# Reworked order of the closing loads on the sync queue of a two-layer GIN kernel with residual layernorm

A Trainium2 kernel in raw Bass, reviewed for correctness before it was run.

## The reference

~~~python
import numpy as np
import jax
import jax.numpy as jnp
def _softmax(x, axis=-1):
    return jax.nn.softmax(x, axis=axis)
def _gelu(x):
    return jax.nn.gelu(x, approximate=True)
def _silu(x):
    return jax.nn.silu(x)
def _sigmoid(x):
    return jax.nn.sigmoid(x)
def _layernorm(x, axis=-1, eps=1e-05):
    m = jnp.mean(x, axis=axis, keepdims=True)
    v = jnp.var(x, axis=axis, keepdims=True)
    return (x - m) / jnp.sqrt(v + eps)
def _scatter_add(tgt, idx, src, axis=0):
    return tgt.at[idx].add(src)
def _segment_sum(src, seg, n):
    return jax.ops.segment_sum(src, seg, n)
kernel_name = 'mk_gnn_resnorm_d1_gnn_r8_228e2d'
def setup_inputs(seed: int=0):
    np.random.seed(seed)
    _w = jnp.asarray
    def _rec_inputs():
        import jax
        import jax.numpy as jnp
        _gk = jax.random.key(seed)
        x = -0.0002117 + 1 * jax.random.normal(jax.random.fold_in(_gk, 1), (12500, 256), jnp.float32)
        src = jax.random.randint(jax.random.fold_in(_gk, 2), (200000,), 0, 12500, jnp.int32)
        dst = jax.random.randint(jax.random.fold_in(_gk, 3), (200000,), 0, 12500, jnp.int32)
        _o = jnp.argsort(dst, stable=True)
        src = src[_o]
        dst = dst[_o]
        return (x, src, dst)
    x, src, dst = _rec_inputs()
    def _L0_gnn_setup():
        import jax, jax.numpy as jnp
        import numpy as np
        N_NODES = 12500
        N_EDGES = 200000
        NFEAT, NHID, NCLASS = (256, 512, 256)
        def _init_params(key):
            ks = jax.random.split(key, 8)
            s = 0.02
            p = {'W1a': jax.random.normal(ks[0], (NFEAT, NHID), jnp.float32) * s, 'b1a': jnp.zeros((NHID,), jnp.float32), 'W1b': jax.random.normal(ks[1], (NHID, NHID), jnp.float32) * s, 'b1b': jnp.zeros((NHID,), jnp.float32), 'W2a': jax.random.normal(ks[2], (NHID, NHID), jnp.float32) * s, 'b2a': jnp.zeros((NHID,), jnp.float32), 'W2b': jax.random.normal(ks[3], (NHID, NCLASS), jnp.float32) * s, 'b2b': jnp.zeros((NCLASS,), jnp.float32), 'eps1': jnp.zeros((), jnp.float32), 'eps2': jnp.zeros((), jnp.float32)}
            return p
        def _gin_agg(h, src, dst, eps, n_nodes):
            agg = jax.ops.segment_sum(h[src], dst, num_segments=n_nodes)
            return (1.0 + eps) * h + agg
        key = jax.random.key(seed)
        kx, ke, kp = jax.random.split(key, 3)
        x = jax.random.normal(kx, (N_NODES, NFEAT), jnp.float32)
        edge_index = jax.random.randint(ke, (2, N_EDGES), 0, N_NODES, jnp.int64)
        inp = {'x': x, 'edge_index': edge_index}
        inp.update(_init_params(kp))
        return inp
    _L0_gnn_all = _L0_gnn_setup()
    _L0_gnn_in = {k: v for k, v in _L0_gnn_all.items() if k in ('W1a', 'b1a', 'W1b', 'b1b', 'W2a', 'b2a', 'W2b', 'b2b', 'eps1', 'eps2')}
    del _L0_gnn_all
    return {'x': x, 'src': src, 'dst': dst, 'L0_gnn_W1a': _L0_gnn_in['W1a'], 'L0_gnn_b1a': _L0_gnn_in['b1a'], 'L0_gnn_W1b': _L0_gnn_in['W1b'], 'L0_gnn_b1b': _L0_gnn_in['b1b'], 'L0_gnn_W2a': _L0_gnn_in['W2a'], 'L0_gnn_b2a': _L0_gnn_in['b2a'], 'L0_gnn_W2b': _L0_gnn_in['W2b'], 'L0_gnn_b2b': _L0_gnn_in['b2b'], 'L0_gnn_eps1': _L0_gnn_in['eps1'], 'L0_gnn_eps2': _L0_gnn_in['eps2']}
def reference(x, src, dst, L0_gnn_W1a, L0_gnn_b1a, L0_gnn_W1b, L0_gnn_b1b, L0_gnn_W2a, L0_gnn_b2a, L0_gnn_W2b, L0_gnn_b2b, L0_gnn_eps1, L0_gnn_eps2):
    import jax
    import jax.numpy as jnp
    def _L0_gnn_ref(x, edge_index, W1a, b1a, W1b, b1b, W2a, b2a, W2b, b2b, eps1, eps2):
        import jax, jax.numpy as jnp
        import numpy as np
        N_NODES = 12500
        N_EDGES = 200000
        NFEAT, NHID, NCLASS = (256, 512, 256)
        def _init_params(key):
            ks = jax.random.split(key, 8)
            s = 0.02
            p = {'W1a': jax.random.normal(ks[0], (NFEAT, NHID), jnp.float32) * s, 'b1a': jnp.zeros((NHID,), jnp.float32), 'W1b': jax.random.normal(ks[1], (NHID, NHID), jnp.float32) * s, 'b1b': jnp.zeros((NHID,), jnp.float32), 'W2a': jax.random.normal(ks[2], (NHID, NHID), jnp.float32) * s, 'b2a': jnp.zeros((NHID,), jnp.float32), 'W2b': jax.random.normal(ks[3], (NHID, NCLASS), jnp.float32) * s, 'b2b': jnp.zeros((NCLASS,), jnp.float32), 'eps1': jnp.zeros((), jnp.float32), 'eps2': jnp.zeros((), jnp.float32)}
            return p
        def _gin_agg(h, src, dst, eps, n_nodes):
            agg = jax.ops.segment_sum(h[src], dst, num_segments=n_nodes)
            return (1.0 + eps) * h + agg
        src, dst = (edge_index[0], edge_index[1])
        n = x.shape[0]
        h = _gin_agg(x, src, dst, eps1, n)
        h = jax.nn.relu(h @ W1a + b1a)
        h = jax.nn.relu(h @ W1b + b1b)
        h = _gin_agg(h, src, dst, eps2, n)
        h = jax.nn.relu(h @ W2a + b2a)
        out = h @ W2b + b2b
        return out
    edge_index = jnp.stack([src, dst])
    x = _layernorm(x + _L0_gnn_ref(x, edge_index, L0_gnn_W1a, L0_gnn_b1a, L0_gnn_W1b, L0_gnn_b1b, L0_gnn_W2a, L0_gnn_b2a, L0_gnn_W2b, L0_gnn_b2b, L0_gnn_eps1, L0_gnn_eps2), axis=-1)
    return x
_drawn_inputs = setup_inputs
def setup_inputs(seed=0):
    import zlib
    import numpy as np
    out = dict(_drawn_inputs(seed))
    spreads = {'L0_gnn_b1a': (0.0, 0.291),
     'L0_gnn_b1b': (0.0, 0.1),
     'L0_gnn_b2a': (0.0, 0.282),
     'L0_gnn_b2b': (0.0, 0.1)}
    factors = {}
    for name, (base, spread) in spreads.items():
        noise = np.random.default_rng([zlib.crc32(name.encode()), seed]).standard_normal(out[name].shape)
        drawn = base * np.exp(spread * noise) if base else spread * noise
        out[name] = jnp.asarray(drawn.astype(out[name].dtype))
    for name, factor in factors.items():
        out[name] = (out[name] * factor).astype(out[name].dtype)
    return out
~~~

## The kernel before

This version deadlocked:

~~~text
DeadlockException: Deadlock detected!
simulate(): machine quiescent with 19 timeline(s) still parked — deadlock:
  core 0 I-2178: parked on DeviceAcquire { device: Engine { engine: PE, component: WAIT_STAGE }, role: OTHER, parts: DeviceParts { mask: 65535, mode: 0 } }
  core 0 I-2178: parked on SemWait { wait: SyncWait { sync_type: semaphore, id: 164, ant_name: Some("zt_done"), wait_mode: sem_ge_imm, wait_value: Some(197), wait_reg: None }, receive_overhead_ns: 29 }
  core 0 I-2179: parked on DeviceAcquire { device: Engine { engine: PE, component: WAIT_STAGE }, role: OTHER, parts: DeviceParts { mask: 65535, mode: 0 } }
  core 0 I-2180: parked on DeviceAcquire { device: Engine { engine: PE, component: WAIT_STAGE }, role: OTHER, parts: DeviceParts { mask: 65535, mode: 0 } }
  core 0 I-2181: parked on DeviceAcquire { device: Engine { engine: PE, component: WAIT_STAGE }, role: OTHER, parts: DeviceParts { mask: 65535, mode: 0 } }
  core 0 I-2183: parked on DeviceAcquire { device: Engine { engine: PE, component: WAIT_STAGE }, role: OTHER, parts: DeviceParts { mask: 65535, mode: 0 } }
  core 0 I-2355: parked on SemWait { wait: SyncWait { sync_type: semaphore, id: 170, ant_name: Some("var_ready"), wait_mode: sem_ge_reg, wait_value: None, wait_reg: Some("Activation_tmp_2352") }, receive_overhead_ns: 8 }
  core 0 I-2357: parked on DeviceAcquire { device: Engine { engine: Activation, component: WAIT_STAGE }, role: OTHER, parts: DeviceParts { mask: 65535, mode: 0 } }
[cut]
~~~

~~~python
import concourse.bass as bass
from concourse import mybir
from contextlib import ExitStack
F32 = mybir.dt.float32
I32 = mybir.dt.int32
ALU = mybir.AluOpType
ACT = mybir.ActivationFunctionType
AX_X = mybir.AxisListType.X
N_NODES, N_EDGES = 12500, 200000
F_IN, F_HID, F_OUT = 256, 512, 256
P = 128
NODES_W = 125
WINS = 4
ROUNDS = N_NODES // (NODES_W * WINS)
N_WIN = ROUNDS * WINS
NODES_R = NODES_W * WINS
TILES = 17
ROOM = TILES * P
GROUPS = [(0, 4), (4, 8), (8, 12), (12, TILES)]
NG = len(GROUPS)
RING = 2 * TILES
PAD_NODE = 1 << 23
SAMPLE = 500
N_SAMP = N_EDGES // SAMPLE
N_BND = N_WIN + 1
SORT_P = 125
SORT_F = N_EDGES // SORT_P
GEN_E = 125
GEN_TILES = N_EDGES // GEN_E
KA = [F_IN // P, F_HID // P]
MB = F_HID // P
F_TAB = [F_IN, F_HID]
F_RES = [F_HID, F_OUT]
LN_EPS = 1e-5
def build(nc, x, src, dst, w1a, b1a, w1b, b1b, w2a, b2a, w2b, b2b, eps1, eps2, out):
    ctx = ExitStack()
    with ctx:
        def sb(name, shape, dt=F32):
            return ctx.enter_context(nc.sbuf_tensor(name, shape, dt))
        def sem(name):
            return ctx.enter_context(nc.semaphore(name))
        def scratch(name, shape, dt=F32):
            return nc.dram_tensor(name, shape, dt, kind="Internal").ap()
        hidden = scratch("hidden", [N_NODES, F_HID])
        src_pad = scratch("src_pad", [N_EDGES + ROOM], I32)
        dst_pad = scratch("dst_pad", [N_EDGES + ROOM], I32)
        samples_dram = scratch("samples_dram", [N_SAMP], I32)
        base_table = [scratch("base_table1", [N_NODES, F_IN]), scratch("base_table2", [N_NODES, F_HID])]
        table = [x, hidden]
        result = [hidden, out]
        rows = sb("rows", [P, RING, F_HID])
        onehot = sb("onehot", [P, 2, TILES, NODES_W])
        src_idx = sb("src_idx", [P, WINS, TILES], I32)
        dst_idx = sb("dst_idx", [P, WINS, TILES], I32)
        node_ids = sb("node_ids", [P, NODES_W])
        own = sb("own", [NODES_W, WINS, F_HID])
        z = sb("z", [NODES_W, WINS, F_HID])
        zT = sb("zT", [P, MB, NODES_R])
        aT = sb("aT", [P, MB, NODES_R])
        staged = sb("staged", [NODES_W, WINS, F_HID])
        resid = sb("resid", [NODES_W, WINS, F_OUT])
        wa = [sb("wa1", [P, KA[0], F_HID]), sb("wa2", [P, KA[1], F_HID])]
        wb = [sb("wb1", [P, MB, F_HID]), sb("wb2", [P, MB, F_OUT])]
        ba = [sb("ba1", [P, MB]), sb("ba2", [P, MB])]
        bb = [sb("bb1", [NODES_W, F_HID]), sb("bb2", [NODES_W, F_OUT])]
        ident = sb("ident", [P, P])
        ones = sb("ones", [P, P])
        eps = sb("eps", [NODES_W, 2])
        own_scale = sb("own_scale", [NODES_W, 2])
        gen_scale = sb("gen_scale", [NODES_W, 2])
        stats = sb("stats", [NODES_W, 6])
        meanvar = sb("meanvar", [NODES_W, WINS, 2])
        var_eps, std, rstd, shift = (sb(n, [NODES_W, WINS]) for n in ("var_eps", "std", "rstd", "shift"))
        pad_src = sb("pad_src", [P, TILES], I32)
        pad_dst = sb("pad_dst", [P, TILES], I32)
        bound_i = sb("bound_i", [N_BND, 1], I32)
        bound = sb("bound", [N_BND, 1])
        sample = sb("sample", [N_BND, N_SAMP], I32)
        below = sb("below", [N_BND, SAMPLE])
        block_i = sb("block_i", [N_BND, 1], I32)
        block = sb("block", [N_BND, 1])
        count = sb("count", [N_BND, 2])
        within = sb("within", [N_BND, SAMPLE], I32)
        first = sb("first", [N_BND, 1])
        unsorted = sb("unsorted", [SORT_P, 1])
        first_row = sb("first_row", [1, N_BND])
        run_len = sb("run_len", [1, N_WIN])
        flags = sb("flags", [1, 8])
        first_i = sb("first_i", [1, N_BND], I32)
        general_i = sb("general_i", [1, 1], I32)
        ids_i = sb("ids_i", [P, NODES_W], I32)
        flat = rows[:, :, :].rearrange("p a b -> p (a b)")
        dst_here = flat[0:SORT_P, 0:SORT_F].bitcast(I32)
        dst_next = flat[0:SORT_P, SORT_F:2 * SORT_F].bitcast(I32)
        falls = flat[0:SORT_P, 2 * SORT_F:3 * SORT_F]
        gen_src = sb("gen_src", [GEN_E, 1], I32)
        gen_dst = sb("gen_dst", [GEN_E, 1], I32)
        gen_row = sb("gen_row", [GEN_E, GEN_E], I32)
        gen_dst_f = sb("gen_dst_f", [GEN_E, 1])
        gen_same = sb("gen_same", [GEN_E, GEN_E])
        gen_before = sb("gen_before", [GEN_E, GEN_E])
        earlier = sb("earlier", [GEN_E, GEN_E])
        gen_dup = sb("gen_dup", [GEN_E, 1])
        gen_to = sb("gen_to", [GEN_E, 1])
        gen_to_i = sb("gen_to_i", [GEN_E, 1], I32)
        gen_in = sb("gen_in", [GEN_E, F_HID])
        gen_sum = sb("gen_sum", [GEN_E, F_HID])
        def banks(name):
            return ctx.enter_context(nc.psum_tensor(name, [P, 2, 512], F32))
        sum_ps, t_ps, a_ps, b_ps = banks("sum_ps"), banks("t_ps"), banks("a_ps"), banks("b_ps")
        setup_dma = sem("setup_dma")
        pad_dma = sem("pad_dma")
        sample_dma = sem("sample_dma")
        sample_in = sem("sample_in")
        weights_in = sem("weights_in")
        eps_in = sem("eps_in")
        pads_set = sem("pads_set")
        tail_set = sem("tail_set")
        consts_set = sem("consts_set")
        block_ready = sem("block_ready")
        within_in = sem("within_in")
        first_ready = sem("first_ready")
        first_across = sem("first_across")
        keep_ready = sem("keep_ready")
        keep_across = sem("keep_across")
        general_ready = sem("general_ready")
        src_loaded = [sem(f"src_loaded{j}") for j in range(WINS)]
        dst_loaded = [sem(f"dst_loaded{j}") for j in range(WINS)]
        own_loaded = sem("own_loaded")
        resid_loaded = sem("resid_loaded")
        rows_landed = [sem(f"rows_landed{t}") for t in range(RING)]
        onehot_built = sem("onehot_built")
        groups_summed = sem("groups_summed")
        z_done = sem("z_done")
        t_ready = sem("t_ready")
        zt_done = sem("zt_done")
        a_ready = sem("a_ready")
        at_done = sem("at_done")
        b_ready = sem("b_ready")
        b_read = sem("b_read")
        staged_done = sem("staged_done")
        var_ready = sem("var_ready")
        std_ready = sem("std_ready")
        rstd_ready = sem("rstd_ready")
        shift_ready = sem("shift_ready")
        stored = sem("stored")
        dve_step = sem("dve_step")
        gen_in_dma = sem("gen_in_dma")
        gen_scaled = sem("gen_scaled")
        gen_base_dma = sem("gen_base_dma")
        gen_gathered = sem("gen_gathered")
        gen_matrix = sem("gen_matrix")
        gen_summed = sem("gen_summed")
        gen_new = sem("gen_new")
        gen_scattered = sem("gen_scattered")
        gen_mask = sem("gen_mask")
        gen_chain = sem("gen_chain")
        ids_moved = sem("ids_moved")
        ln_chain = sem("ln_chain")
        CREDIT = 2 * NG
        def groups_after(w):
            return w * NG + NG + CREDIT
        def load_flag(eng):
            eng.wait_ge(general_ready, 1)
            return eng.value_load(general_i[0:1, 0:1], min_val=0, max_val=1)
        block_ctx = ctx.enter_context(nc.Block())
        @block_ctx.sync
        def _(sp):
            sp.dma_start(dst_here, dst.rearrange("(p f) -> p f", p=SORT_P)).then_inc(setup_dma, 16)
            sp.wait_ge(tail_set, 1)
            sp.dma_start(dst_next[0:SORT_P - 1, :],
                         dst[1:1 + (SORT_P - 1) * SORT_F].rearrange("(p f) -> p f", f=SORT_F)).then_inc(setup_dma, 16)
            sp.dma_start(dst_next[SORT_P - 1:SORT_P, 0:SORT_F - 1],
                         dst[1 + (SORT_P - 1) * SORT_F:N_EDGES].rearrange("(p f) -> p f", p=1)).then_inc(setup_dma, 16)
            with nc.allow_non_contiguous_dma(reason="one sample of each block"):
                sp.dma_start(samples_dram.rearrange("(a b) -> a b", b=1),
                             dst.rearrange("(a b) -> a b", b=SAMPLE)[:, 0:1]).then_inc(sample_dma, 16)
            sp.wait_ge(sample_dma, 16)
            sp.dma_start(sample[:, :], samples_dram.partition_broadcast(N_BND)).then_inc(sample_in, 16)
            for pad, full in ((src_pad, src), (dst_pad, dst)):
                sp.dma_start(pad[0:N_EDGES].rearrange("(a b) -> a b", a=160),
                             full.rearrange("(a b) -> a b", a=160)).then_inc(pad_dma, 16)
            sp.wait_ge(pads_set, 2)
            for pad, tile in ((src_pad, pad_src), (dst_pad, pad_dst)):
                sp.dma_start(pad[N_EDGES:].rearrange("(p t) -> p t", t=TILES), tile[:, :]).then_inc(pad_dma, 16)
            general = load_flag(sp)
            sp.wait_ge(pad_dma, 64)
            def load_window(w, j, r):
                first_edge = sp.value_load(first_i[0:1, bass.ds(w, 1)], min_val=0, max_val=N_EDGES)
                sp.dma_start(src_idx[:, j, :], src_pad[bass.ds(first_edge, ROOM)].rearrange("(p t) -> p t", t=TILES)
                             ).then_inc(src_loaded[j], 16)
                sp.dma_start(dst_idx[:, j, :], dst_pad[bass.ds(first_edge, ROOM)].rearrange("(p t) -> p t", t=TILES)
                             ).then_inc(dst_loaded[j], 16)
            def by_window(rows_ap):
                return rows_ap.rearrange("(j p) f -> p j f", p=NODES_W)
            def round_loads(r, layer, first_round):
                for j in range(WINS):
                    if not (layer == 0 and first_round):
                        sp.wait_ge(groups_summed, groups_after((r - 1) * WINS + j))
                        sp.nop(nofuse=True)
                    load_window(r * WINS + j - layer * N_WIN, j, r)
            def own_load(r, layer):
                node = r * NODES_R - layer * N_NODES
                F = F_TAB[layer]
                with sp.If(general):
                    sp.dma_start(own[:, :, 0:F], by_window(base_table[layer][bass.ds(node, NODES_R), :])
                                 ).then_inc(own_loaded, 16)
                with sp.Else():
                    sp.dma_start(own[:, :, 0:F], by_window(table[layer][bass.ds(node, NODES_R), :])
                                 ).then_inc(own_loaded, 16)
            for layer in range(2):
                F = F_TAB[layer]
                r0 = layer * ROUNDS
                round_loads(r0, layer, True)
                if layer:
                    sp.wait_ge(stored, 16 * ROUNDS)
                    sp.wait_ge(z_done, r0 * WINS)
                    sp.nop(nofuse=True)
                with sp.If(general):
                    base0 = 16 * layer * ROUNDS
                    with sp.Fori(0, ROUNDS) as s:
                        in0 = layer * (16 * ROUNDS + 48 * GEN_TILES)
                        sp.dma_start(own[:, :, 0:F], by_window(table[layer][bass.ds(s * NODES_R, NODES_R), :])
                                     ).then_inc(gen_in_dma, 16)
                        sp.wait_ge(gen_scaled, layer * ROUNDS + s + 1)
                        sp.nop(nofuse=True)
                        sp.dma_start(by_window(base_table[layer][bass.ds(s * NODES_R, NODES_R), :]), z[:, :, 0:F]
                                     ).then_inc(gen_base_dma, 16)
                        sp.wait_ge(gen_base_dma, base0 + s * 16 + 16)
                        sp.nop(nofuse=True)
                    with sp.Fori(0, GEN_TILES) as i:
                        at = i * GEN_E
                        sp.dma_start(gen_src[:, :], src[bass.ds(at, GEN_E)].rearrange("(p o) -> p o", o=1)
                                     ).then_inc(gen_in_dma, 16)
                        sp.dma_start(gen_dst[:, :], dst[bass.ds(at, GEN_E)].rearrange("(p o) -> p o", o=1)
                                     ).then_inc(gen_in_dma, 16)
                        sp.dma_start(gen_row[:, :], dst[bass.ds(at, GEN_E)].partition_broadcast(GEN_E)
                                     ).then_inc(gen_in_dma, 16)
                        sp.wait_ge(gen_scattered, layer * 16 * GEN_TILES + i * 16 + 16)
                        sp.nop(nofuse=True)
                with sp.Else():
                    sp.nop()
                own_load(r0, layer)
                with sp.Fori(r0 + 1, r0 + ROUNDS) as r:
                    round_loads(r, layer, False)
                    sp.wait_ge(z_done, r * WINS)
                    sp.nop(nofuse=True)
                    own_load(r, layer)
                    if layer:
                        sp.wait_ge(z_done, r * WINS + 1)
                        sp.nop(nofuse=True)
                        sp.dma_start(resid[:, :, :],
                                     by_window(x[bass.ds(r * NODES_R - N_NODES - NODES_R, NODES_R), :])
                                     ).then_inc(resid_loaded, 16)
                if layer:
                    sp.wait_ge(shift_ready, ROUNDS - 1)
                    sp.dma_start(resid[:, :, :], by_window(x[N_NODES - NODES_R:N_NODES, :])
                                 ).then_inc(resid_loaded, 16)
            sp.wait_ge(groups_summed, groups_after(2 * N_WIN - WINS))
            sp.nop(nofuse=True)
            sp.dma_start(dst_idx[:, 0, :], dst_pad[N_EDGES:].rearrange("(p t) -> p t", t=TILES)
                         ).then_inc(dst_loaded[0], 16)
            sp.wait_ge(dst_loaded[0], 16 * (2 * ROUNDS + 1))
        @block_ctx.gpsimd
        def _(pool):
            pool.memset(dst_next, PAD_NODE).then_inc(tail_set, 1)
            pool.memset(pad_src[:, :], 0).then_inc(pads_set, 1)
            pool.memset(pad_dst[:, :], PAD_NODE).then_inc(pads_set, 1)
            pool.memset(ones[:, :], 1.0).then_inc(consts_set, 1)
            pool.iota(bound_i[:, :], pattern=[[0, 1]], base=0, channel_multiplier=NODES_W).then_inc(consts_set, 1)
            pool.iota(ids_i[:, :], pattern=[[1, NODES_W]], base=0, channel_multiplier=0).then_inc(consts_set, 1)
            pool.wait_ge(consts_set, 3)
            pool.affine_select(out=ident[:, :], in_=ones[:, :], compare_op=ALU.is_equal, fill=0.0, base=0,
                               pattern=[[-1, P]], channel_multiplier=1).then_inc(consts_set, 1)
            pool.affine_select(out=earlier[:, :], in_=ones[0:GEN_E, 0:GEN_E], compare_op=ALU.is_gt, fill=0.0,
                               base=0, pattern=[[-1, GEN_E]], channel_multiplier=1).then_inc(gen_mask, 1)
            pool.wait_ge(block_ready, 1)
            pool.indirect_dma_start(out=within[:, :], out_offset=None, in_=dst.rearrange("(a b) -> a b", b=SAMPLE),
                                    in_offset=bass.IndirectOffsetOnAxis(ap=block_i[:, 0:1], axis=0)
                                    ).then_inc(within_in, 16)
            general = load_flag(pool)
            for layer in range(2):
                F = F_TAB[layer]
                if layer:
                    pool.wait_ge(stored, 16 * ROUNDS)
                with pool.If(general):
                    per_layer = 16 * ROUNDS + 48 * GEN_TILES
                    with pool.Fori(0, GEN_TILES) as i:
                        pool.wait_ge(gen_in_dma, layer * per_layer + 16 * ROUNDS + i * 48 + 48)
                        pool.nop(nofuse=True)
                        for tile, tab, idx in ((gen_in, table[layer], gen_src), (gen_sum, base_table[layer], gen_dst)):
                            pool.indirect_dma_start(out=tile[:, 0:F], out_offset=None, in_=tab,
                                                    in_offset=bass.IndirectOffsetOnAxis(ap=idx[:, 0:1], axis=0)
                                                    ).then_inc(gen_gathered, 16)
                        pool.wait_ge(gen_new, layer * GEN_TILES + i + 1)
                        pool.nop(nofuse=True)
                        pool.indirect_dma_start(out=base_table[layer],
                                                out_offset=bass.IndirectOffsetOnAxis(ap=gen_to_i[:, 0:1], axis=0),
                                                in_=gen_sum[:, 0:F], in_offset=None,
                                                bounds_check=N_NODES - 1, oob_is_err=False
                                                ).then_inc(gen_scattered, 16)
                        pool.wait_ge(gen_scattered, layer * 16 * GEN_TILES + i * 16 + 16)
                with pool.Else():
                    pool.nop()
                def gather_window(w, j, r):
                    pool.wait_ge(src_loaded[j], 16 * r + 16)
                    for g, (t0, t1) in enumerate(GROUPS):
                        pool.wait_ge(groups_summed, w * NG + g + 1)
                        pool.nop(nofuse=True)
                        for t in range(t0, t1):
                            slot = (j % 2) * TILES + t
                            pool.indirect_dma_start(out=rows[:, slot, 0:F], out_offset=None, in_=table[layer],
                                                    in_offset=bass.IndirectOffsetOnAxis(ap=src_idx[:, j, t:t + 1], axis=0)
                                                    ).then_inc(rows_landed[slot], 16)
                with pool.Fori(layer * ROUNDS, layer * ROUNDS + ROUNDS) as r:
                    for j in range(WINS):
                        gather_window(r * WINS + j, j, r)
        @block_ctx.tensor
        def _(pe):
            pe.wait_ge(consts_set, 4)
            pe.wait_ge(first_ready, 2)
            nc.tensor.matmul(a_ps[0:1, 0, 0:N_BND], first[:, :], ident[0:N_BND, 0:N_BND], start=True, stop=True)
            nc.tensor.matmul(a_ps[0:1, 1, 0:1], unsorted[:, :], ones[0:SORT_P, 0:1], start=True, stop=True
                             ).then_inc(first_across, 1)
            pe.wait_ge(keep_ready, 1)
            nc.tensor.matmul(b_ps[0:NODES_W, 0, 0:1], ones[0:1, 0:NODES_W], flags[0:1, 4:5], start=True, stop=True
                             ).then_inc(keep_across, 1)
            general = load_flag(pe)
            pe.wait_ge(weights_in, 16 * 8)
            pe.sem_inc(groups_summed, CREDIT)
            for layer in range(2):
                F, K = F_TAB[layer], KA[layer]
                r0 = layer * ROUNDS
                with pe.If(general):
                    with pe.Fori(0, GEN_TILES) as i:
                        pe.wait_ge(gen_matrix, layer * GEN_TILES + i + 1)
                        pe.wait_ge(gen_gathered, layer * 32 * GEN_TILES + i * 32 + 32)
                        nc.tensor.matmul(b_ps[0:GEN_E, 0, 0:F], gen_same[:, :], gen_in[:, 0:F], start=True, stop=True
                                         ).then_inc(gen_summed, 1)
                with pe.Else():
                    pe.nop()
                def sum_window(w, j, r, bank_waits=True):
                    pe.wait_ge(onehot_built, w + 1)
                    if bank_waits:
                        pe.wait_ge(z_done, w - 1)
                    for t0, t1 in GROUPS:
                        for t in range(t0, t1):
                            slot = (j % 2) * TILES + t
                            pe.wait_ge(rows_landed[slot], 16 * (2 * r + j // 2 + 1))
                            mm = nc.tensor.matmul(sum_ps[0:NODES_W, j % 2, 0:F], onehot[:, j % 2, t, :],
                                                  rows[:, slot, 0:F], start=(t == 0), stop=(t == TILES - 1))
                        mm.then_inc(groups_summed, 1)
                def transpose_round(q):
                    for j in range(WINS):
                        pe.wait_ge(z_done, q * WINS + j + 1)
                        if j >= 2:
                            pe.wait_ge(zt_done, q * WINS + j - 1)
                        for k in range(K):
                            mm = nc.tensor.transpose(t_ps[:, j % 2, k * NODES_W:(k + 1) * NODES_W],
                                                     z[:, j, k * P:(k + 1) * P], ident[0:NODES_W, 0:NODES_W])
                        mm.then_inc(t_ready, 1)
                def first_product(q):
                    pe.wait_ge(zt_done, q * WINS + WINS)
                    for m in range(MB):
                        if m >= 2:
                            pe.wait_ge(at_done, q * MB + m - 1)
                        for k in range(K):
                            mm = nc.tensor.matmul(a_ps[:, m % 2, 0:NODES_R], wa[layer][:, k, m * P:(m + 1) * P],
                                                  zT[:, k, :], start=(k == 0), stop=(k == K - 1))
                        mm.then_inc(a_ready, 1)
                def second_product(q, windows):
                    pe.wait_ge(at_done, q * MB + MB)
                    for j in windows:
                        if j >= 2:
                            pe.wait_ge(b_read, q * WINS + j - 1)
                        for k in range(MB):
                            mm = nc.tensor.matmul(b_ps[0:NODES_W, j % 2, 0:F_RES[layer]],
                                                  aT[:, k, j * NODES_W:(j + 1) * NODES_W], wb[layer][:, k, :],
                                                  start=(k == 0), stop=(k == MB - 1))
                        mm.then_inc(b_ready, 1)
                for j in range(WINS):
                    sum_window(r0 * WINS + j, j, r0, bank_waits=(layer == 1 or j >= 2))
                with pe.Fori(r0 + 1, r0 + ROUNDS) as r:
                    sum_window(r * WINS, 0, r)
                    transpose_round(r - 1)
                    sum_window(r * WINS + 1, 1, r)
                    first_product(r - 1)
                    sum_window(r * WINS + 2, 2, r)
                    second_product(r - 1, (0, 1))
                    sum_window(r * WINS + 3, 3, r)
                    second_product(r - 1, (2, 3))
                q = r0 + ROUNDS - 1
                transpose_round(q)
                first_product(q)
                pe.wait_ge(b_read, q * WINS)
                second_product(q, range(WINS))
        @block_ctx.scalar
        def _(act):
            with nc.allow_non_contiguous_dma(reason="biases to partitions, once"):
                for layer, (a, b) in enumerate(((w1a, w1b), (w2a, w2b))):
                    act.dma_start(wa[layer][:, :, :], a.rearrange("(k p) n -> p k n", p=P)).then_inc(weights_in, 16)
                    act.dma_start(wb[layer][:, :, :], b.rearrange("(k p) n -> p k n", p=P)).then_inc(weights_in, 16)
                for layer, (a, b) in enumerate(((b1a, b1b), (b2a, b2b))):
                    act.dma_start(ba[layer][:, :], a.rearrange("(m p) -> p m", p=P)).then_inc(weights_in, 16)
                    act.dma_start(bb[layer][:, :], b.partition_broadcast(NODES_W)).then_inc(weights_in, 16)
                for layer, e in enumerate((eps1, eps2)):
                    act.dma_start(eps[:, layer:layer + 1], e.partition_broadcast(NODES_W)).then_inc(eps_in, 16)
            act.wait_ge(weights_in, 16 * 8)
            for layer in range(2):
                K = KA[layer]
                r0 = layer * ROUNDS
                def dense_out(q):
                    for j in range(WINS):
                        act.wait_ge(t_ready, q * WINS + j + 1)
                        nc.scalar.activation(
                            zT[:, 0:K, j * NODES_W:(j + 1) * NODES_W],
                            t_ps[:, j % 2, 0:K * NODES_W].rearrange("p (k n) -> p k n", k=K),
                            ACT.Copy).then_inc(zt_done, 1)
                    for m in range(MB):
                        act.wait_ge(a_ready, q * MB + m + 1)
                        nc.scalar.activation(aT[:, m, :], a_ps[:, m % 2, 0:NODES_R], ACT.Relu,
                                             bias=ba[layer][:, m:m + 1]).then_inc(at_done, 1)
                    if layer == 0:
                        for j in range(WINS):
                            act.wait_ge(b_read, q * WINS + j + 1)
                            nc.scalar.activation(staged[:, j, :], staged[:, j, :], ACT.Relu).then_inc(staged_done, 1)
                    else:
                        act.wait_ge(var_ready, q - ROUNDS + 1)
                        nc.scalar.activation(std[:, :], var_eps[:, :], ACT.Sqrt).then_inc(std_ready, 1)
                        act.wait_ge(shift_ready, q - ROUNDS + 1)
                        for j in range(WINS):
                            nc.scalar.activation(staged[:, j, 0:F_OUT], staged[:, j, 0:F_OUT], ACT.Identity,
                                                 scale=rstd[:, j:j + 1], bias=shift[:, j:j + 1]
                                                 ).then_inc(staged_done, 1)
                    act.wait_ge(staged_done, q * WINS + WINS)
                    node = q * NODES_R - layer * N_NODES
                    act.dma_start(result[layer][bass.ds(node, NODES_R), :].rearrange("(j p) f -> p j f", p=NODES_W),
                                  staged[:, :, 0:F_RES[layer]]).then_inc(stored, 16)
                    act.wait_ge(stored, q * 16 + 16)
                with act.Fori(r0, r0 + ROUNDS - 1) as q:
                    dense_out(q)
                dense_out(r0 + ROUNDS - 1)
        @block_ctx.vector
        def _(dve):
            steps = [0]
            def link(ins):
                steps[0] += 1
                ins.then_inc(dve_step, 1)
                dve.wait_ge(dve_step, steps[0])
            dve.wait_ge(consts_set, 3)
            link(nc.vector.tensor_copy(bound[:, :], bound_i[:, :]))
            nc.vector.tensor_copy(node_ids[:, :], ids_i[:, :])
            dve.wait_ge(sample_in, 16)
            link(nc.vector.tensor_scalar(below[:, 0:N_SAMP], sample[:, :], bound[:, 0:1], None, ALU.is_lt))
            link(nc.vector.tensor_reduce(out=count[:, 0:1], in_=below[:, 0:N_SAMP], axis=AX_X, op=ALU.add))
            link(nc.vector.tensor_scalar(block[:, :], count[:, 0:1], 1.0, 0.0, ALU.subtract, ALU.max))
            nc.vector.tensor_copy(block_i[:, :], block[:, :]).then_inc(block_ready, 1)
            dve.wait_ge(setup_dma, 48)
            link(nc.vector.tensor_tensor(falls, dst_here, dst_next, ALU.is_gt))
            nc.vector.tensor_reduce(out=unsorted[:, :], in_=falls, axis=AX_X, op=ALU.add).then_inc(first_ready, 1)
            dve.wait_ge(within_in, 16)
            link(nc.vector.tensor_scalar(below[:, :], within[:, :], bound[:, 0:1], None, ALU.is_lt))
            link(nc.vector.tensor_reduce(out=count[:, 1:2], in_=below[:, :], axis=AX_X, op=ALU.add))
            nc.vector.scalar_tensor_tensor(out=first[:, :], in0=block[:, :], scalar=float(SAMPLE), in1=count[:, 1:2],
                                           op0=ALU.mult, op1=ALU.add).then_inc(first_ready, 1)
            dve.wait_ge(first_across, 1)
            link(nc.vector.tensor_copy(first_row[:, :], a_ps[0:1, 0, 0:N_BND]))
            link(nc.vector.tensor_tensor(run_len[:, :], first_row[:, 1:N_BND], first_row[:, 0:N_WIN], ALU.subtract))
            link(nc.vector.tensor_reduce(out=flags[:, 0:1], in_=run_len[:, :], axis=AX_X, op=ALU.max))
            link(nc.vector.tensor_scalar(flags[:, 1:2], flags[:, 0:1], float(ROOM), None, ALU.is_gt))
            link(nc.vector.tensor_scalar(flags[:, 2:3], a_ps[0:1, 1, 0:1], 0.0, None, ALU.is_gt))
            link(nc.vector.tensor_tensor(flags[:, 3:4], flags[:, 1:2], flags[:, 2:3], ALU.max))
            link(nc.vector.tensor_scalar(flags[:, 4:5], flags[:, 3:4], -1.0, 1.0, ALU.mult, ALU.add))
            nc.vector.tensor_scalar(flags[:, 5:6], flags[:, 3:4], float(N_EDGES), None, ALU.mult).then_inc(keep_ready, 1)
            dve.wait_ge(keep_ready, 1)
            link(nc.vector.tensor_scalar(first_row[:, :], first_row[:, :], flags[:, 4:5], flags[:, 5:6],
                                         ALU.mult, ALU.add))
            link(nc.vector.tensor_copy(first_i[:, :], first_row[:, :]))
            nc.vector.tensor_copy(general_i[:, :], flags[:, 3:4]).then_inc(general_ready, 1)
            dve.wait_ge(eps_in, 32)
            dve.wait_ge(keep_across, 1)
            nc.vector.tensor_scalar(gen_scale[:, :], eps[:, :], 1.0, None, ALU.add)
            link(nc.vector.tensor_scalar(own_scale[:, :], eps[:, :], b_ps[0:NODES_W, 0, 0:1], 1.0, ALU.mult, ALU.add))
            general = load_flag(dve)
            dve.wait_ge(weights_in, 16 * 8)
            dve.wait_ge(gen_mask, 1)
            def build_onehot(w, slot, dst_slot, r):
                dve.wait_ge(dst_loaded[dst_slot], 16 * r + 16)
                nc.vector.tensor_tensor(
                    onehot[:, slot, :, :], dst_idx[:, dst_slot, :].unsqueeze(2).broadcast_to([P, TILES, NODES_W]),
                    node_ids[:, :].unsqueeze(1).broadcast_to([P, TILES, NODES_W]), ALU.is_equal
                    ).then_inc(onehot_built, 1)
                dve.wait_ge(onehot_built, w + 1)
                nc.vector.tensor_scalar(node_ids[:, :], node_ids[:, :], float(NODES_W), None, ALU.add
                                        ).then_inc(ids_moved, 1)
                dve.wait_ge(ids_moved, 2 * w + 1)
                nc.vector.scalar_tensor_tensor(out=node_ids[:, :], in0=node_ids[:, :], scalar=float(N_NODES),
                                               in1=node_ids[:, :], op0=ALU.is_lt, op1=ALU.mult).then_inc(ids_moved, 1)
                dve.wait_ge(ids_moved, 2 * w + 2)
            build_onehot(0, 0, 0, 0)
            for layer in range(2):
                F, FR = F_TAB[layer], F_RES[layer]
                r0 = layer * ROUNDS
                with dve.If(general):
                    with dve.Fori(0, ROUNDS) as s:
                        per_layer = 16 * ROUNDS + 48 * GEN_TILES
                        dve.wait_ge(gen_in_dma, layer * per_layer + s * 16 + 16)
                        nc.vector.tensor_scalar(z[:, :, 0:F], own[:, :, 0:F], gen_scale[:, layer:layer + 1], None,
                                                ALU.mult).then_inc(gen_scaled, 1)
                    with dve.Fori(0, GEN_TILES) as i:
                        n = i + layer * GEN_TILES
                        dve.wait_ge(gen_in_dma, layer * per_layer + 16 * ROUNDS + i * 48 + 48)
                        nc.vector.tensor_copy(gen_dst_f[:, :], gen_dst[:, :]).then_inc(gen_chain, 1)
                        dve.wait_ge(gen_chain, 5 * n + 1)
                        nc.vector.tensor_scalar(gen_same[:, :], gen_row[:, :], gen_dst_f[:, 0:1], None,
                                                ALU.is_equal).then_inc(gen_matrix, 1)
                        dve.wait_ge(gen_matrix, n + 1)
                        nc.vector.tensor_tensor(gen_before[:, :], gen_same[:, :], earlier[:, :], ALU.mult
                                                ).then_inc(gen_chain, 1)
                        dve.wait_ge(gen_chain, 5 * n + 2)
                        nc.vector.tensor_reduce(out=gen_dup[:, :], in_=gen_before[:, :], axis=AX_X, op=ALU.add
                                                ).then_inc(gen_chain, 1)
                        dve.wait_ge(gen_chain, 5 * n + 3)
                        nc.vector.scalar_tensor_tensor(out=gen_to[:, :], in0=gen_dup[:, :], scalar=float(N_NODES),
                                                       in1=gen_dst_f[:, :], op0=ALU.mult, op1=ALU.add
                                                       ).then_inc(gen_chain, 1)
                        dve.wait_ge(gen_chain, 5 * n + 4)
                        nc.vector.tensor_copy(gen_to_i[:, :], gen_to[:, :]).then_inc(gen_chain, 1)
                        dve.wait_ge(gen_chain, 5 * n + 5)
                        dve.wait_ge(gen_gathered, 32 * n + 32)
                        dve.wait_ge(gen_summed, n + 1)
                        nc.vector.tensor_tensor(gen_sum[:, 0:F], gen_sum[:, 0:F], b_ps[0:GEN_E, 0, 0:F], ALU.add
                                                ).then_inc(gen_new, 1)
                with dve.Else():
                    dve.nop()
                def window_z(w, j, r, reused=True):
                    dve.wait_ge(groups_summed, groups_after(w))
                    dve.wait_ge(own_loaded, 16 * r + 16)
                    if reused:
                        dve.wait_ge(t_ready, (r - 1) * WINS + j + 1)
                    nc.vector.scalar_tensor_tensor(out=z[:, j, 0:F], in0=own[:, j, 0:F],
                                                   scalar=own_scale[:, layer:layer + 1],
                                                   in1=sum_ps[0:NODES_W, j % 2, 0:F],
                                                   op0=ALU.mult, op1=ALU.add).then_inc(z_done, 1)
                def result_window(q, j):
                    v = q * WINS + j
                    dve.wait_ge(b_ready, v + 1)
                    if layer == 0:
                        nc.vector.tensor_tensor(staged[:, j, :], b_ps[0:NODES_W, j % 2, 0:FR], bb[0][:, :], ALU.add
                                                ).then_inc(b_read, 1)
                        return
                    y = staged[:, j, 0:FR]
                    n = v - N_WIN
                    nc.vector.tensor_tensor(y, b_ps[0:NODES_W, j % 2, 0:FR], bb[1][:, :], ALU.add).then_inc(b_read, 1)
                    dve.wait_ge(b_read, v + 1)
                    dve.wait_ge(resid_loaded, (q - ROUNDS) * 16 + 16)
                    nc.vector.tensor_tensor(y, y, resid[:, j, :], ALU.add).then_inc(ln_chain, 1)
                    dve.wait_ge(ln_chain, 3 * n + 1)
                    nc.vector.bn_stats(out=stats[:, :], in_=y).then_inc(ln_chain, 1)
                    dve.wait_ge(ln_chain, 3 * n + 2)
                    dve.nop(nofuse=True)
                    nc.vector.bn_aggr(out=meanvar[:, j, :], in_=stats[:, :]).then_inc(ln_chain, 1)
                    dve.wait_ge(ln_chain, 3 * n + 3)
                def norm_factors(q):
                    if layer == 0:
                        return
                    n = q - ROUNDS
                    nc.vector.tensor_scalar(var_eps[:, :], meanvar[:, :, 1], LN_EPS, None, ALU.add
                                            ).then_inc(var_ready, 1)
                    dve.wait_ge(std_ready, n + 1)
                    nc.vector.reciprocal(rstd[:, :], std[:, :]).then_inc(rstd_ready, 1)
                    dve.wait_ge(rstd_ready, n + 1)
                    nc.vector.scalar_tensor_tensor(out=shift[:, :], in0=meanvar[:, :, 0], scalar=-1.0, in1=rstd[:, :],
                                                   op0=ALU.mult, op1=ALU.mult).then_inc(shift_ready, 1)
                def sums(r, j, reused=True):
                    w = r * WINS + j
                    if reused or j:
                        dve.wait_ge(groups_summed, groups_after(w - 1))
                    build_onehot(w + 1, (j + 1) % 2, (j + 1) % WINS, r + (j + 1) // WINS)
                    window_z(w, j, r, reused)
                for j in range(WINS):
                    sums(r0, j, reused=layer == 1)
                with dve.Fori(r0 + 1, r0 + ROUNDS) as r:
                    sums(r, 0)
                    sums(r, 1)
                    sums(r, 2)
                    result_window(r - 1, 0)
                    result_window(r - 1, 1)
                    sums(r, 3)
                    result_window(r - 1, 2)
                    result_window(r - 1, 3)
                    norm_factors(r - 1)
                for j in range(WINS):
                    result_window(r0 + ROUNDS - 1, j)
                norm_factors(r0 + ROUNDS - 1)
_INS = ['x', 'src', 'dst', 'L0_gnn_W1a', 'L0_gnn_b1a', 'L0_gnn_W1b', 'L0_gnn_b1b', 'L0_gnn_W2a', 'L0_gnn_b2a',
        'L0_gnn_W2b', 'L0_gnn_b2b', 'L0_gnn_eps1', 'L0_gnn_eps2']
def kernel(**inputs):
    import numpy as _np
    import concourse.bacc as _bacc
    from concourse import mybir as _mybir
    from concourse.bass_utils import run_bass_kernel_spmd as _run
    nc = _bacc.Bacc("TRN2", target_bir_lowering=False, num_devices=1)
    arrays, args = {}, []
    for name in _INS:
        a = _np.ascontiguousarray(inputs[name])
        if a.ndim == 0:
            a = a.reshape(1)
        arrays[f"in_{name}"] = a
        args.append(nc.dram_tensor(f"in_{name}", a.shape, _mybir.dt.from_np(a.dtype), kind="ExternalInput").ap())
    out = nc.dram_tensor("out", (N_NODES, F_OUT), _mybir.dt.float32, kind="ExternalOutput").ap()
    build(nc, *args, out)
    r = _run(nc, [arrays], core_ids=[0])
    return r.results[0]["out"]
~~~

## The change

The kernel runs two rounds of edge gathering, one-hot summation and dense layers over 100 node windows each, then adds the residual and normalises. The vector engine builds its one-hot matrices one window ahead, so the sync queue must supply one padding block of `dst_idx` after the last real window. The change issues that block as soon as window 196 is summed, and loads the last residual block afterwards, once round 48's shift factors are done. The vector engine can then finish round 49's sums before it produces the factors that the residual load waits for.

~~~diff
--- before.py
+++ after.py
@@ -251,17 +251,13 @@
                         sp.nop(nofuse=True)
                         sp.dma_start(resid[:, :, :],
                                      by_window(x[bass.ds(r * NODES_R - N_NODES - NODES_R, NODES_R), :])
                                      ).then_inc(resid_loaded, 16)
-                if layer:
-                    sp.wait_ge(shift_ready, ROUNDS - 1)
-                    sp.dma_start(resid[:, :, :], by_window(x[N_NODES - NODES_R:N_NODES, :])
-                                 ).then_inc(resid_loaded, 16)
             sp.wait_ge(groups_summed, groups_after(2 * N_WIN - WINS))
-            sp.nop(nofuse=True)
             sp.dma_start(dst_idx[:, 0, :], dst_pad[N_EDGES:].rearrange("(p t) -> p t", t=TILES)
                          ).then_inc(dst_loaded[0], 16)
-            sp.wait_ge(dst_loaded[0], 16 * (2 * ROUNDS + 1))
+            sp.wait_ge(shift_ready, ROUNDS - 1)
+            sp.dma_start(resid[:, :, :], by_window(x[N_NODES - NODES_R:N_NODES, :])).then_inc(resid_loaded, 16)
         @block_ctx.gpsimd
         def _(pool):
             pool.memset(dst_next, PAD_NODE).then_inc(tail_set, 1)
             pool.memset(pad_src[:, :], 0).then_inc(pads_set, 1)
~~~

## The check

The check is the build for the chip, then a run in the instruction-level simulator with its race detector on. The run must end, and the outputs must be finite and agree with the reference within bounds. The ways it can end:

A. it passes
B. a data race: two accesses to the same memory (SBUF, PSUM or DRAM) that nothing orders, a PSUM bank conflict among them
C. a semaphore race: a wait that different increments can meet, or an increment or clear that is not ordered with a wait and can change what the wait sees
D. deadlock or hang: instructions wait on each other for ever, whether the build finds the cycle, the simulator stops, or the run times out
E. NaN or inf turns up in an output or on the way
F. wrong values: finite, but they differ from the reference by more than the check allows
G. a read of memory that was never written or still holds another tile's data, or an access out of bounds
H. the build refuses the kernel: no space, an operand or instruction that the hardware rules do not allow, or a check of the builder such as low-precision accumulation
I. the chip stops the program with an error

## The review, before the run

The constants are ROUNDS=25, N_WIN=100 and WINS=4. Layer 1 covers rounds 25–49 and windows 100–199.

**Old cycle.** In `sums(49, 3)` the vector engine calls `build_onehot(200, 0, 0, 50)`, which needs `dst_loaded[0] >= 816`. The sync queue previously waited for `shift_ready >= 24` before issuing that load. That value comes from `norm_factors(48)`, which follows `sums(49, 3)` on the vector engine. The new order removes the cycle.

**New tail, traced.**
- `groups_after(196)` = 796, which PE reaches after window 196. Its matmuls waited on `onehot_built >= 197`, so the old `dst_idx[:, 0, :]` has been read.
- The pad load raises `dst_loaded[0]` to 816 (51 loads). The vector engine waits for exactly that, so the deleted sync-side wait protected nothing.
- `window_z(199)` needs `groups_summed` 808, `own_loaded` 800 and `t_ready` 196. All are reached.
- `norm_factors(48)` gives `var_ready` 24, and `shift_ready` 24 follows. The last `resid` load then brings `resid_loaded` to 25×16 = 400, which is what `result_window(49, 0)` asks for.
- Round 48's reads of `resid` finished under the `ln_chain` waits before `shift_ready` 24, so the overwrite is ordered. The earlier 384 was also consumed, so two loads never share the semaphore in flight.
- ACT leaves `dense_out(48)`, and `zt_done` 197 releases PE. `b_read` 196, 197 and 198 release the second product, and `stored` ends at 800. No wait is left unmet.
- The dropped `sp.nop(nofuse=True)` stood before a static DMA with a constant wait. The same pattern appears elsewhere without a nop.

**Buffers reused.**
- `onehot` slot 0 is rewritten only after `groups_after(198)`.
- The store of `staged` for round 48 finishes before ACT starts round 49, so `b_ready` 197 follows it.
- `b_ps`, `a_ps`, `t_ps`, `zT` and `aT` are ordered through `b_read`, `at_done`, `zt_done` and PE program order.
- `dst_pad` is complete after `pad_dma` 64. The Trainium skill's "DMA: Bandwidth & Descriptors" says that only the full count means all data landed, and every load wait here uses the full count.

**Bounds.** A window has about 2000 edges with a deviation near 45. ROOM=2176 is almost four deviations away, so the general path is unlikely to run.

**Least trusted place: `node_ids` in `build_onehot`, between the layers.** The ids start as 0..124 along the free axis, from the iota with `pattern=[[1, NODES_W]]`. After each window 125 is added. Then comes `scalar=float(N_NODES)`, `op0=ALU.is_lt, op1=ALU.mult`, with `node_ids` as both inputs. This computes `(ids < 12500) * ids`.

After w=99 the ids are 12500..12624. The comparison is false in every column, so every column becomes 0. The required values are 0..124, which means subtracting 12500. Multiplying by the mask discards the column offset.

From w=100 on, window i compares against 125·i in all 125 columns. Each of its nodes therefore receives the sum over edges whose `dst` is the window's first node. Layer 0 is correct. Layer 1's aggregate is right only for one node in 125.

Nothing later restores `node_ids`. The values stay finite, and neither a wait nor an access bound notices.

**Size of the error.** Hidden features have a mean square near 0.1. Two independent sums of about 16 edges differ by a mean square near 3 per feature, against about 10 for the true layer-2 input. Through W2a, relu and W2b (scale 0.02) this leaves roughly 0.2–0.3 rms on a pre-normalised row of deviation near 1.1. The error after layernorm is of the order of 0.2, far beyond fp32 tolerance.

The earlier run parked in the tail before any output could be compared, so it could not have revealed this.

Chances: A 4%, B 4%, C 2%, D 4%, E 1%, F 82%, G 1%, H 1%, I 1%.

Forecast: F

## The result

The version gave wrong values.

~~~text
output 0 (12500, 256): relative error 1.983e-01 (under 2e-2 is asked for); farthest at (684, 25): 1.7671970129013062 for -0.5390620231628418
~~~

## The repair

A later version passed the same check. Against the failing version:

~~~diff
--- before.py
+++ after.py
@@ -53,6 +53,7 @@
         src_idx = sb("src_idx", [P, WINS, TILES], I32)
         dst_idx = sb("dst_idx", [P, WINS, TILES], I32)
         node_ids = sb("node_ids", [P, NODES_W])
+        ids_over = sb("ids_over", [P, NODES_W])
         own = sb("own", [NODES_W, WINS, F_HID])
         z = sb("z", [NODES_W, WINS, F_HID])
         zT = sb("zT", [P, MB, NODES_R])
@@ -156,6 +157,7 @@
         gen_mask = sem("gen_mask")
         gen_chain = sem("gen_chain")
         ids_moved = sem("ids_moved")
+        ids_wrapped = sem("ids_wrapped")
         ln_chain = sem("ln_chain")
         CREDIT = 2 * NG
         def groups_after(w):
@@ -489,10 +491,14 @@
                 dve.wait_ge(onehot_built, w + 1)
                 nc.vector.tensor_scalar(node_ids[:, :], node_ids[:, :], float(NODES_W), None, ALU.add
                                         ).then_inc(ids_moved, 1)
-                dve.wait_ge(ids_moved, 2 * w + 1)
-                nc.vector.scalar_tensor_tensor(out=node_ids[:, :], in0=node_ids[:, :], scalar=float(N_NODES),
-                                               in1=node_ids[:, :], op0=ALU.is_lt, op1=ALU.mult).then_inc(ids_moved, 1)
-                dve.wait_ge(ids_moved, 2 * w + 2)
+                dve.wait_ge(ids_moved, w + 1)
+                if dst_slot == WINS - 1:
+                    nc.vector.tensor_scalar(ids_over[:, :], node_ids[:, :], float(N_NODES), -float(N_NODES),
+                                            ALU.is_ge, ALU.mult).then_inc(ids_wrapped, 1)
+                    dve.wait_ge(ids_wrapped, 2 * r + 1)
+                    nc.vector.tensor_tensor(node_ids[:, :], node_ids[:, :], ids_over[:, :], ALU.add
+                                            ).then_inc(ids_wrapped, 1)
+                    dve.wait_ge(ids_wrapped, 2 * r + 2)
             build_onehot(0, 0, 0, 0)
             for layer in range(2):
                 F, FR = F_TAB[layer], F_RES[layer]
~~~

## Which parts matter

Each of these was run through the same check:

- only the part of the repair at lines 56 to 56 (from `own = sb("own", [NODES_W, WINS, F_HID])`) of the failing version: gave wrong values, as before
- only the part of the repair at lines 159 to 159 (from `ln_chain = sem("ln_chain")`) of the failing version: gave wrong values, as before
- the repair without its part at lines 492 to 495 (from `dve.wait_ge(ids_moved, 2 * w + 1)`) of the failing version: gave wrong values, as before

## Why

**Where the fault lies.** It is outside the lines the change touched. It sits in `build_onehot`, in text that the deadlocked version already had:

`nc.vector.scalar_tensor_tensor(out=node_ids[:, :], in0=node_ids[:, :], scalar=float(N_NODES), in1=node_ids[:, :], op0=ALU.is_lt, op1=ALU.mult)`

This computes `(ids < 12500) * ids`. It is the only step that brings the ids back for the second layer.

**The arithmetic.** `node_ids` starts as 0..124, one id per one-hot column. Each call adds 125 after the matrix for window `w` is built.

- For `w` = 0..98 the new ids are at most 12499, the mask is 1 and nothing changes.
- For `w` = 99, the last window of layer 0, the ids go from 12375..12499 to 12500..12624. The mask is 0 in every column, so all 125 columns become 0. The ids needed are 0..124.
- For `w` = 100 + i, every column holds 125·i. All 125 columns of the one-hot matrix are then equal, and each selects the edges whose `dst` is the first node of the window.

So in layer 1 the summing matmul gives every node of a window the first node's neighbour sum. Only that first node gets its own. Nothing restores the lost offsets. The values stay finite, no wait depends on them and no index is built from them, so only the comparison can object.

The tool reports relative error 1.983e-01, farthest at (684, 25). Node 684 = 5·125 + 59 is column 59 of its window, one of the columns that receive another node's sum.

The version before the change parked before any output was compared. The change let the run end, and so exposed the fault.

**The repair.** The part at lines 492 to 495 replaces the mask by a subtraction: `float(N_NODES), -float(N_NODES)` with `ALU.is_ge, ALU.mult` gives -12500 in every column that has passed the end. `ALU.add` then turns 12500..12624 into 0..124. All values are whole numbers far below 2^24, so fp32 holds them exactly. This cures the fault, because layer 1 now compares against the right ids.

The wrap runs only where `dst_slot == WINS - 1`. Window 99 = 4·24 + 3 is such a window. `ids_moved` now rises once per window, which is why its wait becomes `w + 1`. The two steps of the wrap have their own `ids_wrapped`, raised twice per round and waited for at `2 * r + 1` and `2 * r + 2`.

The runs of parts agree. Adding only `ids_over`, or only the semaphore `ids_wrapped`, gave wrong values as before. The repair without the part at lines 492 to 495 also did. The two declarations are there only because the new lines name them.

**What is not settled.** By the code, limiting the wrap to the last window of a round only saves instructions; a version that wraps in every window was not run. No run printed `node_ids` or split the error by node, so the pattern inside a window comes from the code. On the general path `first_i` would be 200000 and the windows would load only padding, so the ids could not matter. That the ids repair cured the result implies the ordinary path ran here.

## On a chip

By the code, a chip would give the same wrong sums in layer 1, and this fault would raise no error, because it is plain arithmetic on the Vector engine and not a matter of timing. This rests on the kernel's code and on the Trainium skill's "VectorE: DVE Perf Modes", which gives the engine fp32 arithmetic; no run on a chip is shown.

## The review in hindsight

The review named the cause and the letter. The deciding step was to carry the ids past the boundary in all columns and not just one: "The comparison is false in every column, so every column becomes 0. The required values are 0..124, which means subtracting 12500." It reached this by leaving the changed lines after their counts had closed and following `node_ids` through both layers.

Its trace of the tail agrees with the run, which ended and reported neither a deadlock nor a race. Its rough estimate of an error "of the order of 0.2" lies close to the reported 1.983e-01. It left open whether the general path would run, calling it only unlikely. The repair's effect supports that reading, since on that path the ids would not have mattered.

## What to carry to other kernels

When a version deadlocked, none of its arithmetic has been compared with the reference. A change that removes the deadlock calls for a review of the whole kernel, not only of the lines it moves.

When a vector of running ids is wrapped at a limit, write out the first and last column just before and just after the wrap. Multiplying by a comparison mask sets every column that has passed the limit to zero, while subtracting the limit from those columns keeps the offsets between them.
